# A change to a kernel

A Trainium2 kernel in raw Bass. Each change is traced through the code before it is run; then its result is given, and at the end why.

## The inputs

The reference program's inputs, by name, type and shape:

~~~text
x: float32 [3125, 256]
src: int32 [53125]
dst: int32 [53125]
edge_type_8: int32 [53125]
edge_weight: float32 [53125]
L0_gnn_W: float32 [2, 128, 256]
L0_gnn_b: float32 [2, 128]
L0_gnn_a: float32 [2, 256]
L1_gnn_W_lin: float32 [256, 256]
L1_gnn_att_l: float32 [1, 8, 32]
L1_gnn_att_r: float32 [1, 8, 32]
L1_gnn_W_res: float32 [256, 256]
L2_gnn_w_in: float32 [256, 256]
L2_gnn_b_in: float32 [256]
L2_gnn_ln1_g: float32 [2, 256]
L2_gnn_ln1_b: float32 [2, 256]
L2_gnn_ln2_g: float32 [2, 256]
L2_gnn_ln2_b: float32 [2, 256]
L2_gnn_wq: float32 [2, 256, 256]
L2_gnn_bq: float32 [2, 256]
L2_gnn_wk: float32 [2, 256, 256]
L2_gnn_bk: float32 [2, 256]
L2_gnn_wv: float32 [2, 256, 256]
L2_gnn_bv: float32 [2, 256]
L2_gnn_wo: float32 [2, 256, 256]
L2_gnn_bo: float32 [2, 256]
L2_gnn_w1: float32 [2, 256, 1024]
L2_gnn_b1: float32 [2, 1024]
L2_gnn_w2: float32 [2, 1024, 256]
L2_gnn_b2: float32 [2, 256]
L3_gnn_weight: float32 [8, 256, 256]
L3_gnn_gamma: float32 [256]
L3_gnn_beta: float32 [256]
~~~

## The kernel

This version passes the check below. Parts that the changes do not touch are left out, as marked.

~~~python
from contextlib import ExitStack
import concourse.bass as bass
from concourse import mybir
fp32, bf16, fp16, i32 = mybir.dt.float32, mybir.dt.bfloat16, mybir.dt.float16, mybir.dt.int32
ALU = mybir.AluOpType
ACT = mybir.ActivationFunctionType
AX = mybir.AxisListType
P = 128
N = 3125
E = 53125
C = 256
NT = -(-N // P)
NL = N - (NT - 1) * P
NP = NT * P
EP = 125
ET = E // EP
U = 4
PAIRS = (E + NT * 255) // 256
PT = 2 * PAIRS
CHUNKS = PT // 16
HT = 8
HALVES = PT // HT
# ... lines 23 to 25 left out
VW = 264
# ... lines 27 to 34 left out
def after(eng, sem, value):
    if isinstance(value, int) and value <= 0:
        return
    eng.wait_ge(sem, value)
# ... lines 39 to 44 left out
    def __init__(self, eng, sem, base=0):
        self.eng, self.sem, self.n = eng, sem, base
# ... lines 47 to 50 left out
class Phase:
# ... lines 52 to 70 left out
    def ps(self, name, shape, dt=fp32):
        return self.ctx.enter_context(self.nc.psum_tensor(f"{self.tag}_{name}", shape, dt))
    def sem(self, name):
        self.sems.append(self.nc.alloc_semaphore(f"{self.tag}_{name}"))
        return self.sems[-1]
# ... lines 76 to 83 left out
    k.ramp = hold.sb("ramp", [P, P])
# ... lines 85 to 87 left out
    k.before = hold.sb("before", [P, P])
# ... lines 89 to 101 left out
        block = ph.block()
        @block.gpsimd
        def _(pool):
            nc.gpsimd.iota(diff[:, :], pattern=[[1, P]], base=0, channel_multiplier=-1)
            nc.gpsimd.iota(ramp_i[:, :], pattern=[[1, PAIRS]], base=0, channel_multiplier=0)
            nc.gpsimd.iota(row_i[:, :], pattern=[[1, 1]], base=0, channel_multiplier=1).then_inc(made, 1)
            nc.gpsimd.memset(k.ones[:, :], 1.0)
# ... lines 109 to 136 left out
    def piece(self, nc, ph, pool, n, ready=None):
# ... lines 138 to 166 left out
    def _(pool):
        for scatter, n in pieces:
            scatter.piece(nc, ph, pool, n)
def bucket_edges(nc, k, tag, key, other, scatter, tile_of, tile_row, nodes):
    stage_all, table = scatter.stage_all, scatter.table
    x, dram = nodes
    with Phase(nc, tag + "_bucket") as ph:
        key_i, other_i = ph.sb("key_i", [EP, ET], i32), ph.sb("other_i", [EP, ET], i32)
        part_i, part = ph.sb("part_i", [EP, ET], i32), ph.sb("part", [EP, ET], bf16)
        hot = ph.sb("hot", [EP, NT, ET], bf16)
# ... lines 177 to 182 left out
        tiles_i, tiles = ph.sb("tiles_i", [P, NT], i32), ph.sb("tiles", [P, NT])
# ... lines 184 to 188 left out
        loaded, own, blank, wiped, fetched, padded, counted, made, summed = (
            ph.sem(n) for n in ("loaded", "own", "blank", "wiped", "fetched", "padded", "counted", "made", "summed"))
        block = ph.block()
# ... lines 192 to 206 left out
        def _(pool):
            nc.gpsimd.memset(empty[:, :, :], 0).then_inc(blank, 1)
            pool.wait_ge(blank, 1)
            nc.gpsimd.memset(empty[:, :, 2:3], NOKEY).then_inc(blank, 2)
        @block.tensor
        def _(pe):
            pe.wait_ge(counted, 1)
            nc.tensor.matmul(lows[:, 0:NT], k.above[0:EP, 0:EP], rows[:, :], start=True, stop=True)
            nc.tensor.matmul(totals[:, 0:NT], k.ones[0:EP, :], rows[:, :], start=True, stop=True)
            nc.tensor.matmul(total_c[:, 0:1], rows[:, :], k.ones[0:EP, 0:1], start=True, stop=True).then_inc(summed, 1)
            pe.wait_ge(made, 1)
            nc.tensor.matmul(end_p[:, 0:1], k.upto[0:NT, 0:NT], col[:, :], start=True, stop=True).then_inc(summed, 1)
            pe.wait_ge(made, 2)
            nc.tensor.matmul(which[:, 0:PAIRS], k.ones[0:NT, :], past[:, :], start=True, stop=True).then_inc(summed, 1)
# ... lines 221 to 264 left out
def sort_edges(nc, k, tag, key, other, etype, weight, scatter, tile_of, tile_row, earlier=None, nodes=None):
    stage_all, table = scatter.stage_all, scatter.table
    arrays = [key, other] + ([etype, weight] if weight is not None else [])
    with ExitStack() as outer:
# ... lines 269 to 307 left out
            def _(pool):
                nc.gpsimd.memset(empty[:, :, :], 0).then_inc(blank, 1)
                pool.wait_ge(blank, 1)
                nc.gpsimd.memset(empty[:, :, 2:3], NOKEY).then_inc(blank, 2)
                if earlier:
                    earlier.piece(nc, ph, pool, 1)
# ... lines 314 to 343 left out
            def _(pe):
                for n in range(len(arrays)):
                    pe.wait_ge(cast, 2 * n + 2)
                    for b in range(4):
                        m = min(P, ET - b * P)
                        last = nc.tensor.transpose(turned[n][:, b * P:b * P + m], rows_f[n][0:m, b, :],
                                                   k.ident[0:m, 0:m])
                    last.then_inc(turn, 1)
        with Phase(nc, tag + "_hist") as ph:
# ... lines 353 to 356 left out
            sums = [ph.ps(f"sums{u}", [P, 512]) for u in range(SLOTS)]
            own, hot, summed, counted = (ph.sem(n) for n in ("own", "hot", "summed", "counted"))
# ... lines 359 to 363 left out
            def _(dve):
# ... lines 365 to 369 left out
                def accumulate(g, u):
                    dve.wait_ge(summed, g + 1)
                    dve.wait_ge(counted, g + 1)
                    nc.vector.tensor_tensor(
                        count[:, bass.ds(g * HIST + 1, HIST), :],
                        sums[u][:, 0:HIST * NT].rearrange("p (t h) -> p t h", h=NT),
                        count[:, bass.ds(g * HIST, 1), :].to_broadcast([P, HIST, NT]), ALU.add).then_inc(counted, 1)
                def body(i):
                    for u in range(SLOTS):
                        g = i * SLOTS + u
                        after(dve, summed, g - SLOTS + 1)
                        nc.vector.tensor_tensor(
                            lo_hot[u][:, :, :], low[:, bass.ds(g * HIST, HIST)].unsqueeze(2).to_broadcast([EP, HIST, P]),
                            k.ramp_b[0:EP, :].unsqueeze(1).to_broadcast([EP, HIST, P]), ALU.is_equal).then_inc(hot, 1)
# ... lines 384 to 388 left out
            def _(pe):
                def body(i):
                    for u in range(SLOTS):
                        g = i * SLOTS + u
                        pe.wait_ge(hot, g + 1)
# ... lines 394 to 402 left out
        with Phase(nc, tag + "_base") as ph:
            base = ph.sb("base", [P, NT])
            tiles_i = ph.sb("tiles_i", [P, NT], i32)
            tiles = ph.sb("tiles", [P, NT])
# ... lines 407 to 416 left out
            own, made, summed = (ph.sem(n) for n in ("own", "made", "summed"))
# ... lines 418 to 420 left out
            def _(pe):
                nc.tensor.matmul(lows[:, 0:NT], k.above[:, :], final, start=True, stop=True)
                nc.tensor.matmul(totals[:, 0:NT], k.ones[:, :], final, start=True, stop=True)
                nc.tensor.matmul(total_c[:, 0:1], final, k.ones[:, 0:1], start=True, stop=True).then_inc(summed, 1)
                pe.wait_ge(made, 1)
                nc.tensor.matmul(end_p[:, 0:1], k.upto[0:NT, 0:NT], col[:, :], start=True, stop=True).then_inc(summed, 1)
                pe.wait_ge(made, 2)
                nc.tensor.matmul(which[:, 0:PAIRS], k.ones[0:NT, :], past[:, :], start=True, stop=True).then_inc(summed, 1)
# ... lines 429 to 449 left out
        with Phase(nc, tag + "_rank") as ph:
# ... lines 451 to 461 left out
            loaded = [ph.sem(f"loaded{u}") for u in range(SLOTS)]
            masked, hot, looked, ranked, took, got, own, finished = (
                ph.sem(n) for n in ("masked", "hot", "looked", "ranked", "took", "got", "own", "finished"))
# ... lines 465 to 468 left out
            def _(sp):
                def body(i):
                    for u in range(SLOTS):
                        g = i * SLOTS + u
                        after(sp, ranked, g - SLOTS + 1)
                        sp.dma_start(keys[u][:, :], key[bass.ds(g * W, W)].partition_broadcast(P)).then_inc(loaded[u], 16)
                rounds(sp, groups // SLOTS, body)
            @block.vector
            def _(dve):
# ... lines 478 to 512 left out
                def body(i):
                    for u in range(SLOTS):
# ... lines 515 to 517 left out
                        nc.vector.tensor_scalar(low_hot[u][:, :], low_i[u % 2][:, :], k.row[:, 0:1], None,
                                                ALU.is_equal).then_inc(hot, 1)
# ... lines 520 to 534 left out
            def _(pe):
                def body(i):
                    for u in range(SLOTS):
                        g = i * SLOTS + u
                        pe.wait_ge(hot, g + 1)
# ... lines 540 to 549 left out
        self.index, self.local = hold.sb("index", [P, PT], i32), hold.sb("local", [P, PT])
# ... lines 551 to 558 left out
def load_order(nc, k, tag, table, order, marks=None):
    with Phase(nc, tag) as ph:
# ... lines 561 to 564 left out
        loaded, own, placed, turn, rowed, sent = (ph.sem(n) for n in ("loaded", "own", "placed", "turn", "rowed", "sent"))
        G, GROUPS = 3, -(-CHUNKS // 3)
        if marks is not None:
# ... lines 568 to 573 left out
            widened, keyed, moved, spread, gathered = (
                ph.sem(n) for n in ("widened", "keyed", "moved", "spread", "gathered"))
        block = ph.block()
        @block.sync
        def _(sp):
            sp.dma_start(raw[:, :, :], table.rearrange("(p t) w -> p t w", p=P)).then_inc(loaded, 16)
            sp.wait_ge(rowed, 1)
            sp.dma_start(order.rows.rearrange("(b p e) -> p b e", p=PT // 4, e=P), local_rows[:, :, :]).then_inc(sent, 16)
            sp.wait_ge(sent, 16)
        @block.tensor
        def _(pe):
            pe.wait_ge(placed, 1)
# ... lines 586 to 608 left out
            def _(act):
                for g in range(GROUPS):
                    m = min(G, CHUNKS - g * G)
                    act.wait_ge(keyed, g + 1)
                    nc.scalar.activation(keys_s[:, g * G:g * G + m, :], keys_p[g % 4][:, 0:m, :], ACT.Copy).then_inc(moved, 1)
        @block.vector
        def _(dve):
# ... lines 616 to 619 left out
            nc.vector.scalar_tensor_tensor(order.local[:, :].rearrange("p (a b) -> p a b", b=2),
                                           order.tile_of[:, :].unsqueeze(2).to_broadcast([P, PAIRS, 2]), -float(P),
                                           key_f[:, 1:PT + 1].rearrange("p (a b) -> p a b", b=2),
                                           ALU.mult, ALU.add).then_inc(placed, 1)
            if marks is not None:
                nc.vector.tensor_copy(wide[:, :, :], key_f[:, :].unsqueeze(2).to_broadcast([P, PT + 2, 8])).then_inc(widened, 1)
# ... lines 626 to 653 left out
class Stream:
    def __init__(self, ph, k, order, index, source, width, ring, slot=None):
        self.k, self.order, self.index, self.source, self.width, self.ring = k, order, index, source, width, ring
        self.rows = ph.sb("rows", [P, ring * U, slot or width])
        self.hot = [ph.sb(f"hot{n}", [P, HT, P]) for n in range(2)]
        self.hotted, self.apart = ph.sem("hotted"), ph.sem("apart")
        self.arrived = [ph.sem(f"arrived{n}") for n in range(ring)]
    def turned_buffers(self, ph):
        self.where = [ph.sb(f"where{n}", [P, HT * P], bf16) for n in range(TB)]
        self.hot_t = [ph.sb(f"hot_t{n}", [P, HT, P]) for n in range(TB)]
        self.located = [ph.sem(f"located{n}") for n in range(TB)]
        self.distant, self.spotted = ph.sem("distant"), ph.sem("spotted")
# ... lines 666 to 677 left out
    def half(self, s):
        at = 2 * s % self.ring * U
        return self.rows[:, at:at + HT, :]
    def locate(self, sp):
        for s in range(HALVES):
            after(sp, self.spotted, s - TB + 1)
            sp.dma_start(self.where[s % TB][:, :],
                         self.order.rows[s * HT * P:(s + 1) * HT * P].partition_broadcast(P)).then_inc(self.located[s % TB], 16)
    def spot(self, nc, act, s, expanded):
        if s >= HALVES:
            return
        where = self.where[s % TB]
        act.wait_ge(self.located[s % TB], 16 * (s // TB + 1))
        nc.scalar.activation(where[:, :], where[:, :], ACT.Abs, bias=self.k.neg_row[:, 0:1]).then_inc(self.distant, 1)
        act.wait_ge(self.distant, s + 1)
# ... lines 693 to 701 stand in the diff
            last = nc.scalar.activation(hot[:, t, :], self.k.ramp[:, :], ACT.Abs, scale=-1.0,
                                        bias=self.order.local[:, s * HT + t:s * HT + t + 1])
        last.then_inc(self.apart, 1)
        act.wait_ge(self.apart, s + 1)
        flat = hot[:, :, :].rearrange("p t e -> p (t e)")
        nc.scalar.activation(flat, flat, ACT.Relu, scale=-1.0, bias=self.k.ones[:, 0:1]).then_inc(self.hotted, 1)
    def node_tiles(self, nc, eng, s):
        _, tiles = nc.values_load_multi_w_load_instructions(
            self.order.tile_row[0:1, 4 * s:4 * s + 4], engines=[eng.engine], min_val=0, max_val=NT - 1,
            skip_runtime_bounds_check_because="the sort clips every node tile to NT - 1")
        return tiles
    def add_pair(self, nc, pe, p, sums, stored, summed, first, width):
        after(pe, stored, p - len(sums) + 1)
        s = p // 4
        for i in range(2):
            last = nc.tensor.matmul(sums[p % len(sums)][:, 0:width], self.hot[s % 2][:, 2 * (p % 4) + i, :],
                                    self.half(s)[:, 2 * (p % 4) + i, first:first + width], start=(i == 0), stop=(i == 1))
        last.then_inc(summed, 1)
def add_to_node(nc, dve, acc, n, sums, width, p, summed, stored):
    dve.wait_ge(summed, p + 1)
    after(dve, stored, p)
    into = flat_tile(acc, n)
    nc.vector.tensor_tensor(into, into, sums[p % len(sums)][:, 0:width], ALU.add).then_inc(stored, 1)
def flash_pass(nc, k, tag, order, marks, source, own_src, acc, dot):
    first = C if dot else 0
    width = VW + (8 if dot else 0)
    with Phase(nc, tag) as ph:
# ... lines 729 to 735 stand in the diff
        ends, tops = ph.sb("ends", [P, 2, P]), ph.sb("tops", [P, 2, P])
        picked, sel, enter = ph.sb("picked", [P, 2, 16]), ph.sb("sel", [P, 2, 16]), ph.sb("enter", [P, 2])
        peak, raised_t, last_peak = ph.sb("peak", [P, P]), ph.sb("raised_t", [P, P]), ph.sb("last_peak", [P, P])
        link = [ph.sb(f"link{n}", [8, 34]) for n in range(2)]
        drop, lead_hot, shape = ph.sb("drop", [8, 1]), ph.sb("lead_hot", [8, P]), ph.sb("shape", [8, 8])
        own, cleared, expanded, multiplied, scored, turn, masked, sent, linked, entered = (
            ph.sem(n) for n in ("own", "cleared", "expanded", "multiplied", "scored", "turn", "masked", "sent", "linked",
                                "entered"))
        lowered, topped, raised, back, copied, weighed, faced, factored, shaped, scaled, fixed, summed, stored = (
            ph.sem(n) for n in ("lowered", "topped", "raised", "back", "copied", "weighed", "faced", "factored", "shaped",
                                "scaled", "fixed", "summed", "stored"))
        block = ph.block()
        copies = 2 if dot else 1
        def chunk(c):
            return 0 <= c < CHUNKS
        def values(s):
            return e.half(s)[:, :, first:first + VW].rearrange("p t (h e) -> p t h e", e=33)
        @block.gpsimd
        def _(pool):
            e.gather(nc, pool, summed)
        @block.sync
        def _(sp):
            e.locate(sp)
        @block.vector
        def _(dve):
# ... lines 761 to 764 left out
            def multiply(j):
                dve.wait_ge(e.arrived[j % RING], 16 * U * (j // RING + 1))
                dve.wait_ge(expanded, j + 1)
                keys = e.rows[:, j % RING * U:(j % RING + 1) * U, 0:C]
                nc.vector.tensor_tensor(keys, own_rows[j % 2][:, :, :], keys, ALU.mult).then_inc(multiplied, 1)
            def fold(s):
                after(dve, turn, s // 2 - 1)
                dve.wait_ge(multiplied, 2 * s + 2)
                nc.vector.tensor_reduce(score[s // 2 % 2][:, s % 2 * HT:(s % 2 + 1) * HT, :],
                                        e.half(s)[:, :, 0:C].rearrange("p t (h d) -> p t h d", h=8),
                                        AX.X, ALU.add).then_inc(scored, 1)
            def total(s):
                after(dve, turn, s // 2 - 1)
                e.wait_rows(dve, s)
                dve.wait_ge(expanded, 2 * s + 2)
# ... lines 780 to 782 left out
            def bend(c):
                dve.wait_ge(multiplied, 2 * c + 2)
                a = score[c % 2][:, :, :]
                step(nc.vector.tensor_tensor(a, a, marks.weight[:, 16 * c:16 * c + 16].unsqueeze(2).to_broadcast([P, 16, 8]),
                                             ALU.mult))
                nc.vector.scalar_tensor_tensor(a, a, 0.2, a, ALU.mult, ALU.max).then_inc(scored, 2)
            def runs(c):
# ... lines 790 to 794 left out
                nc.vector.tensor_tensor(picked[:, :, :], both.unsqueeze(2).to_broadcast([P, 2, 16]),
                                        k.tile_hot[:, :].unsqueeze(1).to_broadcast([P, 2, 16]), ALU.mult).then_inc(masked, 1)
# ... lines 797 to 805 left out
            def lower(c):
# ... lines 807 to 815 left out
                after(dve, back, c)
                nc.vector.tensor_tensor(raised_t[:, :], turn_p[:, 0:P], peak[:, :], ALU.subtract).then_inc(lowered, 1)
                if dot:
                    nc.vector.scalar_tensor_tensor(last_peak[:, :], marks.cut[1][:, c, :], -1.0, peak[:, :],
                                                   ALU.is_lt, ALU.mult).then_inc(topped, 1)
            def face(c):
                dve.wait_ge(linked, c + 1)
                nc.vector.tensor_scalar(drop[:, :], link[c % 2][:, 0:1], link[c % 2][:, 17:18], 0.0,
                                        ALU.subtract, ALU.min).then_inc(faced, 1)
                nc.vector.tensor_scalar(lead_hot[:, :], k.ramp[0:8, :], marks.lead[:, c:c + 1], None, ALU.is_equal)
            def form(c):
                dve.wait_ge(factored, c + 1)
                nc.vector.scalar_tensor_tensor(shape[:, :], k.ident[0:8, 0:8], drop[:, 0:1], k.ident[0:8, 0:8],
                                               ALU.mult, ALU.subtract).then_inc(shaped, 1)
            def weigh(s):
                dve.wait_ge(copied, copies * 2 * (s // 2 + 1))
                v = values(s)
                coef = turn_p[:, P + s % 2 * HT * 8:P + (s % 2 + 1) * HT * 8].rearrange("p (t h) -> p t h", h=8)
                nc.vector.tensor_tensor(v[:, :, :, 0:32], v[:, :, :, 0:32], coef.unsqueeze(3).to_broadcast([P, HT, 8, 32]),
                                        ALU.mult).then_inc(weighed, 1)
            def fix(c, n):
                dve.wait_ge(scaled, c + 1)
                after(dve, stored, 8 * c)
                a = flat_tile(acc, n)[:, 0:VW].rearrange("p (h e) -> p h e", e=33)
                nc.vector.scalar_tensor_tensor(a, link_p[:, 64:72].unsqueeze(2).to_broadcast([P, 8, 33]), 1.0, a,
                                               ALU.add, ALU.mult).then_inc(fixed, 1)
            def add(p, n):
# ... lines 843 to 868 stand in the diff
                        multiply(4 * f + 1)
# ... lines 870 to 899 stand in the diff
            def expand(j):
                if j >= BATCHES:
                    return
                s = j // 2
                if j % 2 == 0:
                    tiles[s] = e.node_tiles(nc, pe, s)
                    pe.wait_ge(e.spotted, s + 1)
                if dot:
                    after(pe, multiplied, j - 1)
                else:
                    after(pe, multiplied, s - 1)
                for b in range(U):
                    n = tiles[s][j % 2 * 2 + b // 2]
# ... lines 913 to 915 left out
                last.then_inc(expanded, 1)
# ... lines 917 to 930 left out
            def turn_back(c):
                pe.wait_ge(raised, c + 1)
                last = nc.tensor.transpose(turn_p[:, P:2 * P], raised_t[:, :], k.ident[:, :])
                if dot:
                    pe.wait_ge(topped, c + 1)
                    last = nc.tensor.transpose(turn_p[:, 2 * P:3 * P], last_peak[:, :], k.ident[:, :])
                last.then_inc(back, 1)
            def scale(c):
# ... lines 939 to 941 left out
            def pairs(s, numbers):
                pe.wait_ge(weighed, s + 1)
                pe.wait_ge(copied, copies * (s + 1))
                pe.wait_ge(e.hotted, s + 1)
                for n in numbers:
                    e.add_pair(nc, pe, 4 * s + n, sums, stored, summed, first, width)
            expand(0)
            for f in range(CHUNKS + 2):
# ... lines 950 to 963 stand in the diff
                    pairs(2 * d + 1, (2, 3))
                if chunk(f):
                    expand(4 * f + 2)
                if chunk(c):
                    scale(c)
# ... lines 969 to 980 stand in the diff
                act.wait_ge(back, c + 1)
                for s in (2 * c, 2 * c + 1):
                    coef = turn_p[:, P + s % 2 * HT * 8:P + (s % 2 + 1) * HT * 8].rearrange("p (t h) -> p t h", h=8)
                    if dot:
                        top = turn_p[:, 2 * P + s % 2 * HT * 8:2 * P + (s % 2 + 1) * HT * 8].rearrange("p (t h) -> p t h", h=8)
                        nc.scalar.activation(e.half(s)[:, :, C + VW:C + VW + 8], top, ACT.Copy).then_inc(copied, 1)
                    nc.scalar.activation(values(s)[:, :, :, 32], coef, ACT.Copy).then_inc(copied, 1)
            e.spot(nc, act, 0, expanded)
            e.spot(nc, act, 1, expanded)
            for f in range(CHUNKS + 1):
# ... lines 991 to 1003 stand in the diff
    with Phase(nc, tag) as ph:
        e = Stream(ph, k, order, order.index, source, W + 2, 6)
        e.turned_buffers(ph)
        own_rows = [ph.ps(f"own_rows{n}", [P, 512]) for n in range(2)]
        sums = [ph.ps(f"sums{n}", [P, 512]) for n in range(4)]
        coef = [ph.ps(f"coef{n}", [P, 512]) for n in range(2)]
        total = [ph.sb(f"total{n}", [P, HT, 2]) for n in range(2)]
        leaky = [ph.sb(f"leaky{n}", [P, HT, 2]) for n in range(2)]
        cleared, expanded, totalled, leaked, raised, placed, weighed, summed, stored = (
            ph.sem(n) for n in ("cleared", "expanded", "totalled", "leaked", "raised", "placed", "weighed", "summed", "stored"))
        block = ph.block()
        def values(s):
            return e.half(s)[:, :, 0:W].rearrange("p t (h e) -> p t h e", e=P + 1)
        @block.gpsimd
        def _(pool):
            e.gather(nc, pool, summed)
        @block.sync
        def _(sp):
            e.locate(sp)
        @block.vector
        def _(dve):
            def bend(s):
                e.wait_rows(dve, s)
                dve.wait_ge(expanded, 2 * s + 2)
                nc.vector.tensor_tensor(total[s % 2][:, :, :], own_rows[s % 2][:, 0:2 * HT].rearrange("p (t h) -> p t h", h=2),
                                        e.half(s)[:, :, W:W + 2], ALU.add).then_inc(totalled, 1)
                dve.wait_ge(totalled, s + 1)
                after(dve, placed, s - 1)
                nc.vector.scalar_tensor_tensor(leaky[s % 2][:, :, :], total[s % 2][:, :, :], 0.2, total[s % 2][:, :, :],
                                               ALU.mult, ALU.max).then_inc(leaked, 1)
            def weigh(s):
                dve.wait_ge(raised, s + 1)
                v = values(s)
                nc.vector.tensor_tensor(v[:, :, :, 0:P], v[:, :, :, 0:P],
                                        coef[s % 2][:, 0:2 * HT].rearrange("p (t h) -> p t h", h=2).unsqueeze(3).to_broadcast([P, HT, 2, P]),
                                        ALU.mult).then_inc(weighed, 1)
            def add(s):
                for n, tile in enumerate(e.node_tiles(nc, dve, s)):
                    add_to_node(nc, dve, acc, tile, sums, W, 4 * s + n, summed, stored)
            nc.vector.memset(acc[:, :, :], 0.0).then_inc(cleared, 1)
            dve.wait_ge(cleared, 1)
            for s in range(HALVES):
# ... lines 1046 to 1051 stand in the diff
        def _(pe):
            def expand(s):
                if s >= HALVES:
                    return
                tiles = e.node_tiles(nc, pe, s)
                pe.wait_ge(e.spotted, s + 1)
                after(pe, totalled, s - 1)
                for b in range(HT):
                    last = nc.tensor.matmul(own_rows[s % 2][:, 2 * b:2 * b + 2], e.hot_t[s % TB][:, b, :],
                                            flat_tile(s_src, tiles[b // 2]), start=True, stop=True)
                last.then_inc(expanded, 2)
            expand(0)
            for s in range(HALVES):
                expand(s + 1)
                pe.wait_ge(weighed, s + 1)
                pe.wait_ge(placed, s + 1)
                pe.wait_ge(e.hotted, s + 1)
                for n in range(4):
                    e.add_pair(nc, pe, 4 * s + n, sums, stored, summed, 0, W)
        @block.scalar
        def _(act):
            e.spot(nc, act, 0, expanded)
            e.spot(nc, act, 1, expanded)
            for s in range(HALVES):
                act.wait_ge(leaked, s + 1)
# ... lines 1077 to 1102 stand in the diff
        def _(pe):
            for s in range(HALVES):
                e.wait_rows(pe, s)
                pe.wait_ge(e.hotted, s + 1)
                for n in range(4):
                    e.add_pair(nc, pe, 4 * s + n, sums, stored, summed, 0, C)
# ... lines 1109 to 1111 left out
def project(nc, k, tag, src, width, weights, bias, sinks, evac, out_width=None, post=None, post_steps=0, extra=None,
# ... lines 1113 to 1120 left out
    with Phase(nc, tag) as ph:
# ... lines 1122 to 1127 left out
        turn_p = [ph.ps(f"turn_p{n}", [P, 512]) for n in range(3)]
        prod = [ph.ps(f"prod{u}", [P, 512]) for u in range(SLOTS)]
        loaded, copied, turn, moved, multiplied, read_a, read_v, own, posted, padded = (
            ph.sem(n) for n in ("loaded", "copied", "turn", "moved", "multiplied", "read_a", "read_v", "own", "posted", "padded"))
        stored = [ph.sem(f"stored{u}") for u in range(SLOTS)]
# ... lines 1133 to 1136 left out
        block = ph.block()
# ... lines 1138 to 1144 left out
        def _(sp):
            for dst, a in loads:
                sp.dma_start(dst, a).then_inc(loaded, 16)
            def body(i):
                for u in range(SLOTS):
# ... lines 1150 to 1156 left out
                    for s in sinks:
                        sp.dma_start(s.dram[bass.ds(t * P, P), :], out[u][:, s.col:s.col + s.width]).then_inc(stored[u], 16)
            if sinks:
                rounds(sp, ROUNDS, body)
                for u in range(SLOTS):
                    sp.wait_ge(stored[u], ROUNDS * 16 * len(sinks))
        @block.scalar
        def _(act):
# ... lines 1165 to 1188 left out
            def body(i):
                for u in range(SLOTS):
                    t = i * SLOTS + u
                    after(act, turn, t - SLOTS + 1)
                    (affine.copy(nc, copy[u][:, :], src, t) if affine else
                     nc.scalar.activation(copy[u][:, :], flat_tile(src, t), ACT.Copy)).then_inc(copied, 1)
# ... lines 1195 to 1203 left out
        def _(pe):
            pe.wait_ge(loaded, 16 * len(loads)) if loads else None
            def multiply(t, u):
                pe.wait_ge(moved, t + 1)
                for n, (c, m) in enumerate(chunks):
# ... lines 1209 to 1211 left out
                    sem, per, upto = ((read_a, na, evac[:n2 + 1].count("a")) if kind == "a"
                                      else (read_v, nv, evac[:n2 + 1].count("v")))
                    after(pe, sem, t2 * per + upto)
# ... lines 1215 to 1218 left out
            def body(i):
                for u in range(SLOTS):
                    t = i * SLOTS + u
                    pe.wait_ge(copied, t + 1)
# ... lines 1223 to 1272 left out
class Norm:
    def __init__(self, ph):
        self.stats = ph.sb("stats", [P, NT, 6])
        self.mean, self.var, self.tmp = (ph.sb(n, [P, NT]) for n in ("row_mean", "row_var", "row_tmp"))
        self.varied, self.rooted, self.scaled = (ph.sem(n) for n in ("row_varied", "row_rooted", "row_scaled"))
# ... lines 1278 to 1312 left out
def attend_update(nc, k, tag, acc, heads, x, guard, residual=None, pieces=()):
    D = C // heads
    with Phase(nc, tag) as ph:
# ... lines 1316 to 1319 left out
        own, loaded, divided, raised = (ph.sem(n) for n in ("own", "loaded", "divided", "raised"))
        block = ph.block()
# ... lines 1322 to 1327 left out
        def _(sp):
            if residual is not None:
                sp.dma_start(res[:, :, :], node_rows(residual)).then_inc(loaded, 16)
        @block.scalar
        def _(act):
            act.wait_ge(divided, 1)
            nc.scalar.activation(body, body, ACT.Exp).then_inc(raised, 1)
            norm.act(nc, act)
        @block.vector
        def _(dve):
# ... lines 1338 to 1347 left out
            dve.wait_ge(raised, 1)
# ... lines 1349 to 1356 left out
def norm_into(nc, tag, x, y, add=None, add_dram=None):
    with Phase(nc, tag) as ph:
        norm = Norm(ph)
        own, loaded = ph.sem("own"), ph.sem("loaded")
        block = ph.block()
        @block.sync
        def _(sp):
            sp.dma_start(add[:, :, :], node_rows(add_dram)).then_inc(loaded, 16)
        @block.scalar
        def _(act):
            norm.act(nc, act)
        @block.vector
        def _(dve):
            step = Chain(dve, own)
            dve.wait_ge(loaded, 16)
            step(nc.vector.tensor_tensor(y[:, :, :], x[:, :, :], add[:, :, :], ALU.add))
            norm.dve(nc, dve, step, y, y)
class Affine:
    def __init__(self, nc, hold, tag, x, gain, bias, loads=()):
        self.scale, self.shift = hold.sb("row_scale", [P, NT]), hold.sb("row_shift", [P, NT])
        self.gain, self.bias = hold.sb("gain", [P, 2]), hold.sb("bias", [P, 2])
        with Phase(nc, tag) as ph:
            norm = Norm(ph)
            own, loaded = ph.sem("own"), ph.sem("loaded")
            block = ph.block()
            @block.sync
            def _(sp):
                for dst, a in ((self.gain, gain), (self.bias, bias)):
                    sp.dma_start(dst[:, :], a.rearrange("(c p) -> p c", p=P), allow_slow_non_contiguous=True).then_inc(loaded, 16)
                for dst, a in loads:
                    sp.dma_start(dst, a, allow_slow_non_contiguous=True).then_inc(loaded, 16)
                sp.wait_ge(loaded, 32 + 16 * len(loads))
            @block.scalar
            def _(act):
                norm.act(nc, act)
            @block.vector
            def _(dve):
                norm.scale_and_shift(nc, dve, Chain(dve, own), x, self.scale, self.shift)
    def copy(self, nc, out, x, t):
        return nc.scalar.activation(out, flat_tile(x, t), ACT.Identity, bias=self.shift[:, bass.ds(t, 1)],
                                    scale=self.scale[:, bass.ds(t, 1)])
# ... lines 1398 to 1405 left out
def feed_forward(nc, k, tag, h, affine, dense):
# ... lines 1407 to 1409 left out
    with Phase(nc, tag) as ph:
# ... lines 1411 to 1413 left out
        turn_p = [ph.ps(f"turn_p{n}", [P, 512]) for n in range(2)]
        up = [ph.ps(f"up{n}", [P, F // 2, P]) for n in range(4)]
        down = [ph.ps(f"down{n}", [P, 512]) for n in range(2)]
        copied, turn, moved, raised, bent, lowered, added, biased = (
            ph.sem(n) for n in ("copied", "turn", "moved", "raised", "bent", "lowered", "added", "biased"))
        block = ph.block()
        def tiles(eng, step):
# ... lines 1421 to 1429 left out
        def _(act):
            def bend(t, u):
                after(act, lowered, t - FS + 1)
                for f in range(F):
                    act.wait_ge(raised, (2 * t + f // (F // 2) + 1))
                    last = nc.scalar.activation(inner[u][:, f, :], up[2 * (u % 2) + f // (F // 2)][:, f % (F // 2), :],
                                                ACT.Gelu, bias=b1_s[:, f:f + 1])
                    if f % (F // 2) == F // 2 - 1:
                        last.then_inc(bent, 1)
# ... lines 1439 to 1486 left out
            def add(t, u):
                dve.wait_ge(lowered, t + 1)
                dve.wait_ge(biased, t + 1)
                nc.vector.tensor_tensor(flat_tile(h, t), flat_tile(h, t), down[u % 2][:, 0:C], ALU.add).then_inc(added, 1)
# ... lines 1491 to 1501 left out
def self_merge(nc, tag, acc, self_score, kv_rows, agg, h, h_dram):
    with Phase(nc, tag) as ph:
        v = ph.sb("v", [P, NT, VW])
        both, top = ph.sb("both", [P, 2, NT, 8]), ph.sb("top", [P, NT, 8])
        z, flag = ph.sb("z", [P, NT, 8]), ph.sb("flag", [P, NT, 8])
        own, loaded, ready, raised = (ph.sem(n) for n in ("own", "loaded", "ready", "raised"))
        block = ph.block()
        @block.sync
        def _(sp):
            sp.dma_start(v[:, :, :], kv_rows[:, C:C + VW].rearrange("(t p) c -> p t c", p=P)).then_inc(loaded, 16)
            sp.dma_start(h[:, :, :], node_rows(h_dram)).then_inc(loaded, 16)
            sp.wait_ge(loaded, 32)
        @block.scalar
        def _(act):
            act.wait_ge(ready, 1)
            nc.scalar.activation(both[:, :, :, :], both[:, :, :, :], ACT.Exp).then_inc(raised, 1)
        @block.vector
        def _(dve):
            step = Chain(dve, own)
            heads = lambda a: a[:, :, 0:VW].rearrange("p t (h e) -> p t h e", e=33)
            sums, peak = heads(acc), acc[:, :, VW:VW + 8]
# ... lines 1523 to 1543 left out
        block = ph.block()
        @block.sync
        def _(sp):
            for dst, src in pairs:
                sp.dma_start(dst, src).then_inc(done, 16)
            sp.wait_ge(done, 16 * len(pairs))
# ... lines 1550 to 1552 left out
        bank = ph.ps("bank", [P, 4, P])
        loaded, turn = ph.sem("loaded"), ph.sem("turn")
        block = ph.block()
        @block.sync
        def _(sp):
            sp.dma_start(rows[:, :, :], w_dram.rearrange("h d c -> d h c")).then_inc(loaded, 16)
        @block.tensor
        def _(pe):
            pe.wait_ge(loaded, 16)
            for c in range(2):
                for h in range(2):
                    last = nc.tensor.transpose(bank[:, 2 * c + h, :], rows[:, h, c * P:(c + 1) * P], k.ident[:, :])
            last.then_inc(turn, 1)
        @block.vector
        def _(dve):
            dve.wait_ge(turn, 1)
            nc.vector.tensor_copy(w[:, :, :].rearrange("p c m -> p (c m)"), bank[:, :, :].rearrange("p a b -> p (a b)"))
def batch_norm_out(nc, k, acc, x, gamma, beta, out):
    with Phase(nc, "bn") as ph:
        norm = Norm(ph)
        g, b = ph.sb("g", [P, C]), ph.sb("b", [P, C])
        mean, scale = ph.sb("node_mean", [P, C]), ph.sb("node_scale", [P, C])
# ... lines 1575 to 1577 left out
        own, loaded, folded, summed, varied, rooted, ready, stored = (
            ph.sem(n) for n in ("own", "loaded", "folded", "summed", "varied", "rooted", "ready", "stored"))
        block = ph.block()
        @block.sync
        def _(sp):
            sp.dma_start(g[:, :], gamma.partition_broadcast(P)).then_inc(loaded, 16)
            sp.dma_start(b[:, :], beta.partition_broadcast(P)).then_inc(loaded, 16)
            sp.wait_ge(ready, 1)
            full = (NT - 1) * P
            sp.dma_start(out[0:full, :].rearrange("(t p) c -> p t c", p=P), x[:, 0:NT - 1, :]).then_inc(stored, 16)
            sp.dma_start(out[full:N, :], x[0:NL, NT - 1, :]).then_inc(stored, 16)
            sp.wait_ge(stored, 32)
        @block.tensor
        def _(pe):
            for n in range(2):
                pe.wait_ge(folded, n + 1)
                nc.tensor.matmul(total[:, n, :], k.ones[:, :], col[:, :], start=True, stop=True).then_inc(summed, 1)
        @block.scalar
        def _(act):
            act.wait_ge(varied, 1)
            nc.scalar.activation(scale[:, :], scale[:, :], ACT.Sqrt).then_inc(rooted, 1)
            norm.act(nc, act)
# ... lines 1600 to 1678 left out
    def add(dve, step, tile, out, e):
        step(nc.vector.tensor_tensor(flat_tile(h, tile), flat_tile(h, tile), out[:, 0:C], ALU.add))
# ... lines 1681 to 1705 left out
        before = ph.sb("before", [P, NT, C])
        norm_into(nc, "norm3", h, h, add=before, add_dram=x_dram)
def build(nc, t, out, scratch):
    Phase.used = []
    with Phase(nc, "all") as hold:
        k = make_constants(nc, hold)
        x_dram = scratch("x_rows", (NP, C))
        with Phase(nc, "dst") as held:
            order = Order(held, scratch("local_dst", (PT * P,), bf16))
# ... lines 1715 to 1754 left out
~~~

## The check

Each version is built for the chip and then run in the instruction-level simulator with its race detector on. The run must end, and the outputs must be finite and agree with the reference within bounds. A version can fail by a data race, a semaphore race, a deadlock, NaN or inf, wrong values, a read of memory that it has not written, or a refusal by the build. The simulator fills memory that was never written with NaN and refuses most reads of bytes that still belong to an earlier tile.

## Change 1, to the kernel above

~~~diff
--- before.py
+++ after.py
@@ -693,9 +693,12 @@
         after(act, expanded, 2 * (s - TB + 1))
         nc.scalar.activation(self.hot_t[s % TB][:, :, :].rearrange("p t e -> p (t e)"), where[:, :], ACT.Relu,
                              bias=self.k.ones[:, 0:1], scale=-1.0).then_inc(self.spotted, 1)
-    def mark(self, nc, act, s, summed):
-        if s >= HALVES:
-            return
+    def mark(self, nc, dve, s, summed):
+        after(dve, summed, 4 * (s - 1))
+        nc.vector.tensor_tensor(self.hot[s % 2][:, :, :],
+                                self.order.local[:, s * HT:(s + 1) * HT].unsqueeze(2).to_broadcast([P, HT, P]),
+                                self.k.ramp[:, :].unsqueeze(1).to_broadcast([P, HT, P]), ALU.is_equal).then_inc(self.hotted, 1)
+    def mark_by_act(self, nc, act, s, summed):
         after(act, summed, 4 * (s - 1))
         hot = self.hot[s % 2]
         for t in range(HT):
@@ -729,7 +732,7 @@
         e = Stream(ph, k, order, order.index, source, C + VW if dot else VW + 8, RING, C + VW + 8 if dot else VW + 8)
         e.turned_buffers(ph)
         own_rows = [ph.ps(f"own_rows{n}", [P, U, C] if dot else [P, 512]) for n in range(2)]
-        sums = [ph.ps(f"sums{n}", [P, 512]) for n in range(2 if dot else 4)]
+        sums = [ph.ps(f"sums{n}", [P, 512]) for n in range(3 if dot else 5)]
         turn_p = ph.ps("turn_p", [P, 512])
         link_p = turn_p[:, 3 * P:4 * P]
         score = [ph.sb(f"score{n}", [P, 16, 8]) for n in range(2)]
@@ -843,26 +846,22 @@
                 add_to_node(nc, dve, acc, n, sums, width, p, summed, stored)
             for f in range(CHUNKS + 2):
                 c, d = f - 1, f - 2
-                if chunk(d):
-                    tiles = e.node_tiles(nc, dve, 2 * d + 1)
                 if chunk(f) and dot:
                     multiply(4 * f)
-                if chunk(d):
-                    add(8 * d + 4, tiles[0])
                 if chunk(c):
                     runs(c)
                 if chunk(d):
+                    tiles = e.node_tiles(nc, dve, 2 * d + 1)
+                    add(8 * d + 4, tiles[0])
                     add(8 * d + 5, tiles[1])
                 if chunk(c):
                     links(c)
                     face(c)
                 if chunk(d):
                     add(8 * d + 6, tiles[2])
+                    add(8 * d + 7, tiles[3])
                 if chunk(c):
                     form(c)
-                if chunk(d):
-                    add(8 * d + 7, tiles[3])
-                if chunk(c):
                     lower(c)
                 if chunk(f):
                     if dot:
@@ -870,30 +869,28 @@
                         fold(2 * f)
                     else:
                         total(2 * f)
+                if chunk(c) and not dot:
+                    e.mark(nc, dve, 2 * c, summed)
                 if chunk(f) and dot:
                     multiply(4 * f + 2)
                 if chunk(c):
-                    tiles = e.node_tiles(nc, dve, 2 * c)
                     weigh(2 * c)
+                    if not dot:
+                        e.mark(nc, dve, 2 * c + 1, summed)
                 if chunk(f):
                     if dot:
                         multiply(4 * f + 3)
+                        fold(2 * f + 1)
                     else:
                         total(2 * f + 1)
+                        bend(f)
                 if chunk(c):
+                    weigh(2 * c + 1)
+                    tiles = e.node_tiles(nc, dve, 2 * c)
                     fix(c, tiles[0])
                     dve.wait_ge(fixed, c + 1)
-                    add(8 * c, tiles[0])
-                    weigh(2 * c + 1)
-                    add(8 * c + 1, tiles[1])
-                if chunk(f):
-                    if dot:
-                        fold(2 * f + 1)
-                    else:
-                        bend(f)
-                if chunk(c):
-                    add(8 * c + 2, tiles[2])
-                    add(8 * c + 3, tiles[3])
+                    for n in range(4):
+                        add(8 * c + n, tiles[n])
         @block.tensor
         def _(pe):
             tiles = {}
@@ -950,14 +947,12 @@
                 c, d = f - 1, f - 2
                 if chunk(c):
                     turn_scores(c)
-                if chunk(d):
-                    pairs(2 * d + 1, (0,))
                 if chunk(f):
                     expand(4 * f + 1)
                 if chunk(c):
                     send(c)
                 if chunk(d):
-                    pairs(2 * d + 1, (1,))
+                    pairs(2 * d + 1, (0, 1))
                 if chunk(c):
                     spread(c)
                 if chunk(d):
@@ -969,12 +964,10 @@
                     turn_back(c)
                 if chunk(f):
                     expand(4 * f + 3)
-                if chunk(c):
-                    pairs(2 * c, (0,))
                 if chunk(f):
                     expand(4 * f + 4)
                 if chunk(c):
-                    pairs(2 * c, (1, 2, 3))
+                    pairs(2 * c, (0, 1, 2, 3))
         @block.scalar
         def _(act):
             def place(c):
@@ -991,13 +984,15 @@
                 c = f - 1
                 e.spot(nc, act, 2 * f + 2, expanded)
                 if chunk(c):
-                    e.mark(nc, act, 2 * c, summed)
+                    if dot:
+                        e.mark_by_act(nc, act, 2 * c, summed)
                     act.wait_ge(faced, c + 1)
                     nc.scalar.activation(drop[:, :], drop[:, :], ACT.Exp).then_inc(factored, 1)
                     act.wait_ge(lowered, c + 1)
                     nc.scalar.activation(raised_t[:, :], raised_t[:, :], ACT.Exp).then_inc(raised, 1)
                     place(c)
-                    e.mark(nc, act, 2 * c + 1, summed)
+                    if dot:
+                        e.mark_by_act(nc, act, 2 * c + 1, summed)
                 e.spot(nc, act, 2 * f + 3, expanded)
 def source_pass(nc, k, tag, order, source, s_src, acc):
     W = 2 * (P + 1)
@@ -1046,6 +1041,7 @@
                 bend(s)
                 if s:
                     add(s - 1)
+                e.mark(nc, dve, s, summed)
                 weigh(s)
             add(HALVES - 1)
         @block.tensor
@@ -1077,26 +1073,24 @@
                 after(act, weighed, s - 1)
                 nc.scalar.activation(coef[s % 2][:, 0:2 * HT].rearrange("p (t h) -> p t h", h=2), leaky[s % 2][:, :, :], ACT.Exp, scale=-1.0).then_inc(raised, 1)
                 nc.scalar.activation(values(s)[:, :, :, P], leaky[s % 2][:, :, :], ACT.Exp, scale=-1.0).then_inc(placed, 1)
-                e.mark(nc, act, s, summed)
                 e.spot(nc, act, s + 2, expanded)
 def plain_pass(nc, k, tag, order, index, source, acc):
     with Phase(nc, tag) as ph:
         e = Stream(ph, k, order, index, source, C, 6)
-        sums = [ph.ps(f"sums{n}", [P, 512]) for n in range(7)]
+        sums = [ph.ps(f"sums{n}", [P, 512]) for n in range(8)]
         cleared, summed, stored = (ph.sem(n) for n in ("cleared", "summed", "stored"))
         block = ph.block()
         @block.gpsimd
         def _(pool):
             e.gather(nc, pool, summed)
-        @block.scalar
-        def _(act):
-            for s in range(HALVES):
-                e.mark(nc, act, s, summed)
         @block.vector
         def _(dve):
             nc.vector.memset(acc[:, :, :], 0.0).then_inc(cleared, 1)
             dve.wait_ge(cleared, 1)
+            e.mark(nc, dve, 0, summed)
             for s in range(HALVES):
+                if s + 1 < HALVES:
+                    e.mark(nc, dve, s + 1, summed)
                 for n, tile in enumerate(e.node_tiles(nc, dve, s)):
                     add_to_node(nc, dve, acc, tile, sums, C, 4 * s + n, summed, stored)
         @block.tensor
~~~

### Trace

1. The hunks in order.
   - `Stream.mark` becomes one DVE `tensor_tensor` with `is_equal` into `hot[s % 2]`, incrementing `hotted`. The ACT form is renamed `mark_by_act`. The `s >= HALVES` guard goes.
   - `flash_pass`: `sums` goes from 2/4 to 3/5 banks.
   - DVE loop: the adds of half 2d+1 are regrouped. `fold(2f+1)`/`bend(f)` move ahead of `weigh(2c+1)`, `fix(c)` and the adds of half 2c. DVE marks are added when not `dot`.
   - PE loop: `pairs` are regrouped.
   - ACT loop: marks remain only with `dot`.
   - `source_pass`: the mark moves from ACT to DVE, between `add(s - 1)` and `weigh(s)`.
   - `plain_pass`: `sums` goes from 7 to 8, the ACT block goes, and DVE marks one half ahead.

2. PSUM space. With `dot`, `own_rows` is [P, 4, 256] fp32 = 4096 bytes, two banks, twice: 4. `turn_p` is 1 and `sums` 3, total 8. Without `dot`: 2 + 1 + 5 = 8. `plain_pass`: 8. `source_pass` is unchanged at 2 + 4 + 2 = 8, so the outer phases hold no bank while it runs. The chip has 8 banks, so all fit exactly.

3. Operands of the new mark. `order.local` [P, 8] broadcasts to [P, 8, 128], and `k.ramp` [P, 128] to the same shape. Both are SBUF inputs at partition 0, and the output is fp32 SBUF. `order.local` and `k.ramp` were already read by the ACT form in these passes. For integers, relu(1 - |x|) and `is_equal` give the same 0 or 1.

4. Guard. E = 53125 and NT = 25 give PAIRS = 59500 // 256 = 232, PT = 464, CHUNKS = 29, HALVES = 58. The calls reach at most 2·28+1 = 57. In `plain_pass` `if s + 1 < HALVES` stops at 57. No call exceeds the range.

5. Does the DVE mark overwrite `hot` while PE reads it? mark(s) waits for `summed` 4(s-1), so halves 0 to s-2 are finished, including the last user of `hot[s % 2]`. In `plain_pass`, mark(0) and mark(1) wait for nothing, and mark(2) at s = 1 waits for 4, with pairs 0..3 reading `hot[0]`. PE waits `hotted` s+1. Ordered both ways.

6. Can `plain_pass` hang? At s = 10 DVE waits for `summed` 40 before adding pair 40. Pair 39 on PE needs `stored` 32, and DVE has already issued adds 0..39. Its `hotted` 10 came a trip earlier. No cycle. At s = 57 no further mark is made.

7. `source_pass`. mark(s) waits for `summed` 4(s-1), and add(s-1) has already required `summed` 4s. PE's pairs of half s need `weighed`, `placed` and `hotted` s+1, all of which follow without needing PE. ACT loses a `summed` wait. Its `coef[s % 2]` write is still guarded by `after(act, weighed, s - 1)`, and its row writes come after `leaked` s+1, hence after `e.wait_rows`. PE waits `placed`. Closed.

8. `flash_pass` with `dot`, hang test at f = 5 (c = 4, d = 3). PE sequence: turn_scores(4), expand(21), send(4), pairs 28 and 29, spread(4), pairs 30 and 31, expand(22), scale, turn_back, expand(23), expand(24), pairs 32..35. Pair 28 needs `stored` 26 and pair 29 needs 27; adds 24..27 ended the previous DVE trip. Pair 31 needs 29, from add(28), which DVE issues after runs(4). Add(31) now precedes form(4), but pair 31 sits right after spread(4) as before, and the old add(30) already stood behind spread(4) too. Then form and lower release scale and turn_back.

9. Same trip, second part. expand(24) needs `multiplied` 23, which is multiply(22), and `spotted` 13, spot(12) being first in ACT's trip. multiply(23) needs expand(23), which comes before the pairs on PE. weigh(9) needs only `copied`. fix(4) needs `scaled` 5 and `stored` 32. Pair 35 needs `stored` 33, from add(32), which needs only pair 32. No cycle. The row arrivals needed by multiply(23) were demanded before the adds of half 2c in the old order too.

10. Without `dot` there are five banks. mark(8) waits for `summed` 28, met by the previous PE trip. mark(9) waits for 32, pairs 28..31, whose adds DVE has passed. pairs(8) needs `hotted` 9 and `weighed` 9. pairs(9) in the next trip needs `hotted` 10, from mark(9). First trips: at f = 1, mark(0) and mark(1) wait for nothing. Last: at f = 29, mark(56) and mark(57); at f = 30 only d acts, and `tiles` is loaded before its use. No hang.

11. Small buffers. `shape` and `lead_hot` are read by scale(c) and rewritten at trip c+1. fix(c) waits `scaled` c+1 on DVE before that. `drop`: form(c) waits `factored` c+1 and comes ahead of face(c+1). `raised_t` keeps `after(dve, back, c)`. The moved adds keep their `stored` chain, and fix keeps `after(dve, stored, 8 * c)`.

12. The `turn_p` bank is the delicate place. weigh(2c+1) and fix(c) read it on DVE, and turn_scores(c+1) writes it on PE. Formerly `bend(f)` or `fold(2f+1)` stood after both, so a wait on `scored` covered them. Now `scored` rises earlier. Does something else order them? The Trainium skill says a PE write and a VectorE read of one bank and quadrant at once is a collision, so it matters.

13. With `dot`: before turn_scores(c+1), PE issues pair 8c+3, which waits `stored` ≥ 8c+3-3+1 = 8c+1. That is add(8c), which stands after weigh(2c+1), fix(c) and `dve.wait_ge(fixed, c + 1)`. Closed.

14. Without `dot`: pair 8c+3 waits only for `stored` 8c-1, and `pairs` waits `weighed` 2c+1, which is weigh(2c). No printed line orders fix(c) before turn_scores(c+1). The body of `turn_scores` is left out, so a wait there on `fixed` is neither shown nor excluded. ACT's reads in place(c) are covered, because weigh(2c) waits `copied` 2(c+1) and pairs wait for weigh(2c).

15. Weighing. Space, values, counts and cycles close on printed lines. The riskiest access is the `turn_p` read in `fix(c)` without `dot`, against the next transpose. With `dot` it closes by `after(pe, stored, p - len(sums) + 1)`; without it the closing wait would have to be in the left-out body. No printed line shows a fault, so a pass is forecast, with a data race on that bank as the main alternative.

Verdict before the run: it passes the check (chance of passing: 73 in 100).

### Result

The version passed the check. It also gave the right result on a Trainium2 chip.

## Why change 1 passed

A near version failed with a data race:

~~~text
PsumBankConflict: PSUM bank conflict (core 0): DVE READ(edge1_turn_p) and the earlier Activation READ(edge1_turn_p) both use PSUM bank 7, partitions 0-31, and nothing orders them: the earlier instruction is Activation instruction #881 and engine DVE is only synchronized with Activation instructions through #880.
Prior Instruction I-24267 : ACT Activation out=[dt.float32@edge1_rows_set+2208:[[10880, 128], [272, 8], [33, 8]]] in=[dt.float32@edge1_turn_p_set+192:[[512, 128], [1, 64]], 0, 1, 0] func=ActivationFunctionType.Copy  update:S[edge1_copied]++1
[cut]
~~~

From that version to this one (the hunks that bear on the fault; 15 others are left out):

~~~diff
--- before.py
+++ after.py
@@ -829,7 +832,8 @@
                                                ALU.mult, ALU.subtract).then_inc(shaped, 1)
             def weigh(s):
-                dve.wait_ge(copied, copies * (s + 1))
+                dve.wait_ge(copied, copies * 2 * (s // 2 + 1))
                 v = values(s)
-                nc.vector.tensor_tensor(v[:, :, :, 0:32], v[:, :, :, 0:32], v[:, :, :, 32:33].to_broadcast([P, HT, 8, 32]),
+                coef = turn_p[:, P + s % 2 * HT * 8:P + (s % 2 + 1) * HT * 8].rearrange("p (t h) -> p t h", h=8)
+                nc.vector.tensor_tensor(v[:, :, :, 0:32], v[:, :, :, 0:32], coef.unsqueeze(3).to_broadcast([P, HT, 8, 32]),
                                         ALU.mult).then_inc(weighed, 1)
             def fix(c, n):
@@ -870,28 +870,26 @@
                     else:
                         total(2 * f)
+                if chunk(c) and not dot:
+                    e.mark(nc, dve, 2 * c, summed)
                 if chunk(f) and dot:
                     multiply(4 * f + 2)
                 if chunk(c):
-                    tiles = e.node_tiles(nc, dve, 2 * c)
                     weigh(2 * c)
+                    if not dot:
+                        e.mark(nc, dve, 2 * c + 1, summed)
                 if chunk(f):
                     if dot:
                         multiply(4 * f + 3)
+                        fold(2 * f + 1)
                     else:
                         total(2 * f + 1)
+                        bend(f)
                 if chunk(c):
+                    weigh(2 * c + 1)
+                    tiles = e.node_tiles(nc, dve, 2 * c)
                     fix(c, tiles[0])
                     dve.wait_ge(fixed, c + 1)
-                    add(8 * c, tiles[0])
-                    weigh(2 * c + 1)
-                    add(8 * c + 1, tiles[1])
-                if chunk(f):
-                    if dot:
-                        fold(2 * f + 1)
-                    else:
-                        bend(f)
-                if chunk(c):
-                    add(8 * c + 2, tiles[2])
-                    add(8 * c + 3, tiles[3])
+                    for n in range(4):
+                        add(8 * c + n, tiles[n])
         @block.tensor
         def _(pe):
~~~

Both engines that read `turn_p` share one bank. In `place(c)` ACT copies the coefficients of half 2c and then of half 2c+1 out of it; on DVE, `weigh` and `fix(c)` (through `link_p`) read it. The PSUM page counts two reads by different engines in one bank and quadrant as a collision.

The near version waited `dve.wait_ge(copied, copies * (s + 1))` and issued `fix` before `weigh(2 * c + 1)`. Without `dot`, `copies` is 1, so `weigh(2c)` let DVE go on at 2c+1, with ACT's second copy unordered. The message names that copy: its input starts at element 192 = P + 64, the odd half, and its row slot is 272 = VW + 8. The DVE read is likely `fix(c)`, since the near `weigh` took its factor from the rows.

Here `dve.wait_ge(copied, copies * 2 * (s // 2 + 1))` makes even `weigh(2c)` wait for 2c+2. The kernel before the change already had that line. The change also puts `weigh(2c+1)` ahead of `fix(c)`.

Against the next PE write, `dot` closes through `stored` 8c+1. Without `dot` the deciding wait stands in left-out lines.

The trace in hindsight. The forecast was right. Step 14 cites the `copied` wait that matters, but only to cover ACT's reads against PE; the DVE read against the ACT read was never examined. Its open doubt, `fix(c)` before `turn_scores(c+1)` without `dot`, rested on left-out lines; the run reported no conflict there, without showing which line orders it.

Step 6, "Its `hotted` 10 came a trip earlier", is false: `mark(9)` is issued at s = 8, two trips before s = 10.

Step 7, "all of which follow without needing PE", is false: `leaked` s+1 needs `expanded` 2s+2, and `mark(s)` and `weigh(s)` stand behind `add(s - 1)`, which needs `summed` 4s. All that PE work is issued earlier, so no cycle forms.

To carry over. When reads of a PSUM bank shared by ACT and DVE are reordered, check that they are ordered: where the DVE read comes after ACT's, that DVE waits for the last ACT read of the chunk in that bank, not only for the half it consumes, since two reads also collide.
